# Edge loop rescheduled: segment sums split into two PE stages with a double-buffered partial, early-chunk normalisation and transposes moved

A Trainium2 kernel in raw Bass, reviewed for correctness before it was run.

## The reference

~~~python
import numpy as np
import jax
import jax.numpy as jnp
def _softmax(x, axis=-1):
    return jax.nn.softmax(x, axis=axis)
def _gelu(x):
    return jax.nn.gelu(x, approximate=True)
def _silu(x):
    return jax.nn.silu(x)
def _sigmoid(x):
    return jax.nn.sigmoid(x)
def _layernorm(x, axis=-1, eps=1e-05):
    m = jnp.mean(x, axis=axis, keepdims=True)
    v = jnp.var(x, axis=axis, keepdims=True)
    return (x - m) / jnp.sqrt(v + eps)
def _scatter_add(tgt, idx, src, axis=0):
    return tgt.at[idx].add(src)
def _segment_sum(src, seg, n):
    return jax.ops.segment_sum(src, seg, n)
kernel_name = 'mk_gnn_preln_d1_gnn_r8_18fdc4'
def setup_inputs(seed: int=0):
    np.random.seed(seed)
    _w = jnp.asarray
    def _rec_inputs():
        import jax
        import jax.numpy as jnp
        _gk = jax.random.key(seed)
        x = -8.776e-05 + 1 * jax.random.normal(jax.random.fold_in(_gk, 1), (12500, 128), jnp.float32)
        src = jax.random.randint(jax.random.fold_in(_gk, 2), (400000,), 0, 12500, jnp.int32)
        dst = jnp.minimum((12500 * jax.random.uniform(jax.random.fold_in(_gk, 3), (400000,)) ** 2.0).astype(jnp.int32), 99999)
        _o = jnp.argsort(dst, stable=True)
        src = src[_o]
        dst = dst[_o]
        edge_attr_64 = 0.000167468 + 1.0002 * jax.random.normal(jax.random.fold_in(_gk, 11), (400000, 64), jnp.float32)
        return (x, src, dst, edge_attr_64)
    x, src, dst, edge_attr_64 = _rec_inputs()
    def _L0_gnn_setup():
        import jax, jax.numpy as jnp
        import numpy as np
        N_NODES = 5000
        N_EDGES = 80000
        ATOM_DIM = 128
        BOND_DIM = 64
        HIDDEN = 128
        key = jax.random.key(seed)
        ks = jax.random.split(key, 11)
        x = jax.random.normal(ks[0], (N_NODES, ATOM_DIM), dtype=jnp.float32)
        edge_index = jax.random.randint(ks[1], (2, N_EDGES), 0, N_NODES, dtype=jnp.int64)
        edge_attr = jax.random.normal(ks[2], (N_EDGES, BOND_DIM), dtype=jnp.float32)
        s1 = 1.0 / np.sqrt(ATOM_DIM + BOND_DIM)
        s2 = 1.0 / np.sqrt(HIDDEN)
        s3 = 1.0 / np.sqrt(ATOM_DIM + HIDDEN)
        msg_w1 = jax.random.uniform(ks[3], (ATOM_DIM + BOND_DIM, HIDDEN), minval=-s1, maxval=s1, dtype=jnp.float32)
        msg_b1 = jax.random.uniform(ks[4], (HIDDEN,), minval=-s1, maxval=s1, dtype=jnp.float32)
        msg_w2 = jax.random.uniform(ks[5], (HIDDEN, HIDDEN), minval=-s2, maxval=s2, dtype=jnp.float32)
        msg_b2 = jax.random.uniform(ks[6], (HIDDEN,), minval=-s2, maxval=s2, dtype=jnp.float32)
        upd_w1 = jax.random.uniform(ks[7], (ATOM_DIM + HIDDEN, HIDDEN), minval=-s3, maxval=s3, dtype=jnp.float32)
        upd_b1 = jax.random.uniform(ks[8], (HIDDEN,), minval=-s3, maxval=s3, dtype=jnp.float32)
        upd_w2 = jax.random.uniform(ks[9], (HIDDEN, HIDDEN), minval=-s2, maxval=s2, dtype=jnp.float32)
        upd_b2 = jax.random.uniform(ks[10], (HIDDEN,), minval=-s2, maxval=s2, dtype=jnp.float32)
        return {'x': x, 'edge_index': edge_index, 'edge_attr': edge_attr, 'msg_w1': msg_w1, 'msg_b1': msg_b1, 'msg_w2': msg_w2, 'msg_b2': msg_b2, 'upd_w1': upd_w1, 'upd_b1': upd_b1, 'upd_w2': upd_w2, 'upd_b2': upd_b2}
    _L0_gnn_all = _L0_gnn_setup()
    _L0_gnn_in = {k: v for k, v in _L0_gnn_all.items() if k in ('msg_w1', 'msg_b1', 'msg_w2', 'msg_b2', 'upd_w1', 'upd_b1', 'upd_w2', 'upd_b2')}
    del _L0_gnn_all
    return {'x': x, 'src': src, 'dst': dst, 'edge_attr_64': edge_attr_64, 'L0_gnn_msg_w1': _L0_gnn_in['msg_w1'], 'L0_gnn_msg_b1': _L0_gnn_in['msg_b1'], 'L0_gnn_msg_w2': _L0_gnn_in['msg_w2'], 'L0_gnn_msg_b2': _L0_gnn_in['msg_b2'], 'L0_gnn_upd_w1': _L0_gnn_in['upd_w1'], 'L0_gnn_upd_b1': _L0_gnn_in['upd_b1'], 'L0_gnn_upd_w2': _L0_gnn_in['upd_w2'], 'L0_gnn_upd_b2': _L0_gnn_in['upd_b2']}
def reference(x, src, dst, edge_attr_64, L0_gnn_msg_w1, L0_gnn_msg_b1, L0_gnn_msg_w2, L0_gnn_msg_b2, L0_gnn_upd_w1, L0_gnn_upd_b1, L0_gnn_upd_w2, L0_gnn_upd_b2):
    import jax
    import jax.numpy as jnp
    def _L0_gnn_ref(x, edge_index, edge_attr, msg_w1, msg_b1, msg_w2, msg_b2, upd_w1, upd_b1, upd_w2, upd_b2):
        import jax, jax.numpy as jnp
        import numpy as np
        N_NODES = 5000
        N_EDGES = 80000
        ATOM_DIM = 128
        BOND_DIM = 64
        HIDDEN = 128
        row, col = (edge_index[0], edge_index[1])
        m_in = jnp.concatenate([x[row], edge_attr], axis=1)
        h = jax.nn.relu(m_in @ msg_w1 + msg_b1)
        messages = h @ msg_w2 + msg_b2
        aggregated = jax.ops.segment_sum(messages, col, num_segments=x.shape[0])
        u_in = jnp.concatenate([x, aggregated], axis=1)
        u = jax.nn.relu(u_in @ upd_w1 + upd_b1)
        updated_x = u @ upd_w2 + upd_b2
        return updated_x
    edge_index = jnp.stack([src, dst])
    h = jnp.maximum(_layernorm(x, axis=-1), 0.0)
    x = x + _L0_gnn_ref(h, edge_index, edge_attr_64, L0_gnn_msg_w1, L0_gnn_msg_b1, L0_gnn_msg_w2, L0_gnn_msg_b2, L0_gnn_upd_w1, L0_gnn_upd_b1, L0_gnn_upd_w2, L0_gnn_upd_b2)
    return x
_drawn_inputs = setup_inputs
def setup_inputs(seed=0):
    import zlib
    import numpy as np
    out = dict(_drawn_inputs(seed))
    spreads = {}
    factors = {'L0_gnn_upd_b1': 5.842}
    for name, (base, spread) in spreads.items():
        noise = np.random.default_rng([zlib.crc32(name.encode()), seed]).standard_normal(out[name].shape)
        drawn = base * np.exp(spread * noise) if base else spread * noise
        out[name] = jnp.asarray(drawn.astype(out[name].dtype))
    for name, factor in factors.items():
        out[name] = (out[name] * factor).astype(out[name].dtype)
    return out
~~~

## The kernel before

This version passed the check below.

Parts that the change does not touch are left out, as marked.

~~~python
from contextlib import ExitStack
import concourse.bass as bass
from concourse import mybir
F32 = mybir.dt.float32
I32 = mybir.dt.int32
ALU = mybir.AluOpType
ACT = mybir.ActivationFunctionType
AX_X = mybir.AxisListType.X
P = 128
UNROLL = 5
TILES = 5
CHUNK = TILES * P
WINDOW = 128
WIDE = 256
EARLY = 15
ROWS = 4
EPS = 1e-5
BACK = [1, 2, 2, 2, 2]
BACK_SIX = [2, 2, 2, 2, 2, 2]
CREDIT = 6
def after(step, back=0):
    return step + (CREDIT + 1 - back)
def gnn_layer(nc, x, src, dst_rows, dst_cols, attr, w_src, w_attr, b_msg1, w_msg2_t, b_msg2, w_node, w_agg, b_upd1,
              w_upd2, b_upd2, out):
    N, D = x.shape
    CHUNKS, K_ATTR, _ = attr.shape
    BODIES = (CHUNKS - EARLY) // UNROLL
    NP = N // (ROWS * UNROLL * 5)
    J = N // NP
    GROUPS = J // ROWS
    GBODIES = GROUPS // UNROLL
    BLOCK = UNROLL * ROWS
    WINDOWS = -(-N // WIDE)
    PADDED = max(WINDOWS * WIDE, N - 1 + WINDOW)
    CP = dst_rows.shape[0]
    CUT = [(0, NP // 16 * 16), (NP // 16 * 16, NP)]
    assert D == P and CHUNKS % UNROLL == 0 and EARLY % UNROLL == 0 and EARLY + GROUPS < BODIES and CP * UNROLL == CHUNKS
    assert GROUPS % UNROLL == 0 and GBODIES > 3 and NP <= P and NP * J == N
    table = nc.dram_tensor("table", (N, D), F32, kind="Internal").ap()
    ranges = nc.dram_tensor("ranges", (2, CHUNKS), F32, kind="Internal").ap()
# ... lines 41 to 43 left out
    with ExitStack() as ctx:
        def sb(name, shape, dt=F32):
            return ctx.enter_context(nc.sbuf_tensor(name, shape, dt))
        def ps(name, shape):
            return ctx.enter_context(nc.psum_tensor(name, shape, F32))
        def sem(name):
            return ctx.enter_context(nc.semaphore(name))
# ... lines 51 to 60 left out
        b_msg2_rep = sb("b_msg2_rep", [D, P])
        w_both = w_msg2_t_sb
        bias_both = b_msg2_rep
        identity = sb("identity", [P, P])
        eps = sb("eps", [P, 1])
        x_all = sb("x_all", [NP, J, D])
# ... lines 67 to 79 left out
        span_row = attr_space[K_ATTR:K_ATTR + 1, CHUNK:CHUNK + CHUNKS]
        base_row = attr_space[K_ATTR:K_ATTR + 1, CHUNK + CHUNKS:CHUNK + 2 * CHUNKS].bitcast(I32)
        hidden = sb("hidden", [P, UNROLL, TILES * D])
        space = sb("space", [P, UNROLL * ROWS * D])
        mask = space[:, 0:2 * TILES * WINDOW].rearrange("p (k t w) -> p k t w", k=2, t=TILES)
        mask_wide = space[:, 0:TILES * WIDE].rearrange("p (t w) -> p t w", t=TILES)
        h_early_t = space[:, 2 * CHUNK:3 * CHUNK]
        h_early = space[:, 3 * CHUNK:4 * CHUNK].rearrange("p (t d) -> p t d", t=TILES)
        dst_chunks = attr_space[0:CP, :].bitcast(I32).rearrange("p (k f) -> p k f", k=UNROLL)
        part_space = sb("part_space", [P, WIDE])
        part = part_space[:, 0:WINDOW]
        mask_sum = part_space[:, WINDOW:2 * WINDOW]
        index_early = sb("index_early", [P, EARLY, TILES], I32)
        early = sb("early", [P, EARLY, TILES, D])
        stats_early = sb("stats_early", [P, TILES, 6])
        sum_early = sb("sum_early", [P, TILES])
        gap_early = sb("gap_early", [P, TILES])
        squares_early = sb("squares_early", [P, TILES])
        rstd_early = sb("rstd_early", [P, TILES])
        shift_early = sb("shift_early", [P, TILES])
        stats = part_space[0:NP, 0:BLOCK * 6].rearrange("p (b q) -> p b q", q=6)
        mean_sum = sb("mean_sum", [NP, BLOCK])
        mean_gap = sb("mean_gap", [NP, BLOCK])
# ... lines 103 to 105 left out
        table_out = space[0:NP, :].rearrange("p (k r d) -> p k r d", k=UNROLL, r=ROWS)
        iota_sb = space[:, 0:WIDE]
        h = rows[0:NP, :, 0:ROWS, :]
        h_t = hidden[:, :, 0:ROWS * NP]
        u = h_t
        pre = ps("pre", [P, 2, 1024])
        seg = ps("seg", [P, 2, 512])
        iota_ps = ps("iota_ps", [P, 512])
        spare = ps("spare", [P, 512])
        iota = iota_ps[:, 0:WIDE]
        bank = [pre[:, 0, 0:512], pre[:, 0, 512:1024], pre[:, 1, 0:512], pre[:, 1, 512:1024], iota_ps[:, :]]
        w_loaded = sem("w_loaded")
        w_late_loaded = sem("w_late_loaded")
# ... lines 119 to 138 left out
        scales_made = sem("scales_made")
        h_made = sem("h_made")
        h_turned = sem("h_turned")
        h_t_made = sem("h_t_made")
        table_ready = sem("table_ready")
        update_ready = sem("update_ready")
        table_made = sem("table_made")
        update_made = sem("update_made")
        table_stored = [sem(f"table_stored{k}") for k in range(UNROLL)]
        pool_turns = sem("pool_turns")
# ... lines 149 to 152 left out
        pre_ready = sem("pre_ready")
        summed = sem("summed")
        relued = sem("relued")
        masks_made = sem("masks_made")
        mask_sums_made = sem("mask_sums_made")
        hidden_summed = sem("hidden_summed")
        part_copied = sem("part_copied")
        seg_ready = sem("seg_ready")
        accumulated = sem("accumulated")
        rel_made = sem("rel_made")
        wide_masks = sem("wide_masks")
        wide_ready = sem("wide_ready")
        wide_added = sem("wide_added")
        wide_copied = sem("wide_copied")
        wide_summed = sem("wide_summed")
        x_biased = sem("x_biased")
# ... lines 169 to 177 left out
        early_scales = sem("early_scales")
        early_normal = sem("early_normal")
        early_turned = sem("early_turned")
        early_moved = sem("early_moved")
# ... lines 182 to 185 left out
        W_LOADS = [(w_src_sb[:, :], w_src), (w_node_sb[:, :], w_node), (b_msg1_bc[:, :], b_msg1.to_broadcast([P, D])),
                   (b_upd1_col[:, :], b_upd1)]
        W_LATE = [(w_msg2_t_sb[:, :], w_msg2_t), (b_msg2_col[:, :], b_msg2), (w_agg_sb[:, :], w_agg),
# ... lines 189 to 192 left out
        def _(sp):
# ... lines 194 to 208 left out
            def store_table(i):
                for k in range(UNROLL):
                    g = i * UNROLL + k
                    sp.wait_ge(table_made, after(g))
                    for p, q in CUT:
                        sp.dma_start(table_rows[p:q, bass.ds(g * ROWS, ROWS), :], table_out[p:q, k])\
# ... lines 215 to 224 left out
            sp.dma_start(span_row, ranges[1:2, :]).then_inc(base_loaded, 16)
            def load_chunks(i, n, steps):
                for k in range(UNROLL):
                    c = i * UNROLL + (k + EARLY)
                    sp.wait_ge(summed, after(n + k, steps))
                    sp.dma_start(index[:, k, :], src[bass.ds(c, 1)].rearrange("a p t -> p (a t)"))\
                        .then_inc(index_loaded[k], 16)
                    sp.dma_start(attrs[:, k, :], attr[bass.ds(c, 1)].rearrange("a f e -> f (a e)"))\
                        .then_inc(attr_loaded[k], 16)
            with sp.Fori(0, EARLY) as i:
                load_chunks(i, i * (UNROLL + 1), UNROLL + 1)
                sp.wait_ge(summed, after(i * (UNROLL + 1), 1))
                sp.dma_start(attrs_early, attr[bass.ds(i, 1)].rearrange("a f e -> f (a e)")).then_inc(attr_early_loaded, 16)
            with sp.Fori(EARLY, BODIES) as i:
                load_chunks(i, i * UNROLL + EARLY, UNROLL)
            def store(g, groups):
                sp.wait_ge(o_made, after(g + groups - 1))
                for p, q in CUT:
                    sp.dma_start(out_rows[p:q, bass.ds(g * ROWS, groups * ROWS), :],
# ... lines 244 to 246 left out
            LAST = [3, 1, 1]
# ... lines 248 to 251 left out
        def _(pool):
            pool.memset(identity[:, :], 1.0).then_inc(pool_turns, 1)
            pool.wait_ge(pool_turns, 1)
            pool.affine_select(out=identity[:, :], in_=identity[:, :], compare_op=ALU.is_equal, fill=0.0, base=0,
                               pattern=[[-1, P]], channel_multiplier=1).then_inc(consts_made, 1)
            pool.memset(eps[:, :], EPS).then_inc(consts_made, 1)
            pool.iota(iota_sb, pattern=[[1, WIDE]], base=0, channel_multiplier=0,
                      allow_small_or_imprecise_dtypes=True).then_inc(iota_made, 1)
            pool.wait_ge(index_early_loaded, 16)
            for c in range(EARLY):
# ... lines 262 to 275 left out
        def _(pe):
            pe.wait_ge(w_loaded, 16 * len(W_LOADS))
            pe.wait_ge(consts_made, 2)
            def turn_h(g, k):
                pe.wait_ge(h_made, after(g))
                pe.wait_ge(h_t_made, after(g, BACK[k]))
                for r in range(ROWS):
                    last = pe.transpose(pre[:, k % 2, r * NP:(r + 1) * NP], h[:, k, r, :], identity[0:NP, 0:NP])
                last.then_inc(h_turned, 1)
            def node_products(g, k):
                pe.wait_ge(h_t_made, after(g))
                pe.wait_ge(table_made, after(g, BACK[k]))
                for r in range(ROWS):
                    last = pe.matmul(seg[0:NP, k % 2, r * D:(r + 1) * D], h_t[:, k, r * NP:(r + 1) * NP],
                                     w_src_sb[:, :], start=True, stop=True)
                last.then_inc(table_ready, 1)
                pe.wait_ge(update_made, after(g, BACK[k]))
                pe.matmul(pre[:, k % 2, 512:512 + ROWS * NP], w_node_sb[:, :], h_t[:, k, :],
                          start=True, stop=True).then_inc(update_ready, 1)
            def node_groups(i, last):
                for k in range(UNROLL):
                    if not last or k + 1 < UNROLL:
                        turn_h(i * UNROLL + (k + 1), (k + 1) % UNROLL)
                    node_products(i * UNROLL + k, k)
            turn_h(0, 0)
            with pe.Fori(0, GBODIES - 1) as i:
                node_groups(i, False)
            node_groups(GBODIES - 1, True)
            pe.wait_ge(w_late_loaded, 16 * len(W_LATE))
            pe.wait_ge(b_rep_made, 1)
            pe.matmul(spare[:, 0:D], w_msg2_t_sb[:, :], w_agg_sb[:, :], start=True, stop=True)
            pe.matmul(spare[:, D:2 * D], b_msg2_rep[:, :], w_agg_sb[:, :], start=True, stop=True).then_inc(prod_ready, 1)
            def attr_products(i, n, k, back):
                pe.wait_ge(attr_loaded[k], i * 16 + 16)
                pe.wait_ge(summed, after(n + k, back[k]))
                for t in range(TILES):
                    last = pe.matmul(pre[:, k % 2, t * D:(t + 1) * D], attrs[:, k, t * P:(t + 1) * P],
                                     w_attr_sb[0:K_ATTR, :], start=True, stop=True)
                last.then_inc(pre_ready, 1)
            def early_products(i, n):
                pe.wait_ge(attr_early_loaded, i * 16 + 16)
                pe.wait_ge(early_moved, i * 2 + 2)
                pe.wait_ge(summed, after(n + UNROLL, 2))
                for t in range(TILES):
                    pe.matmul(pre[:, UNROLL % 2, t * D:(t + 1) * D], attrs_early[:, t * P:(t + 1) * P],
                              w_attr_sb[K_ATTR:, :], start=True, stop=False)
                    last = pe.matmul(pre[:, UNROLL % 2, t * D:(t + 1) * D], h_early_t[:, t * P:(t + 1) * P],
                                     w_src_sb[:, :], start=False, stop=True)
                last.then_inc(pre_ready, 1)
            def turn_early(i, k):
                if k == 2:
                    pe.wait_ge(early_normal, i + 1)
                    for t in range(TILES - 1):
                        last = pe.transpose(spare[:, t * P:(t + 1) * P], h_early[:, t, :], identity[:, :])
                    last.then_inc(early_turned, 1)
                if k == 3:
                    pe.wait_ge(early_moved, i * 2 + 1)
                    pe.transpose(spare[:, 0:P], h_early[:, TILES - 1, :], identity[:, :]).then_inc(early_turned, 1)
            def hidden_slot(k):
                return k if k < UNROLL else 2
            def segment_sums(n, k):
                pe.wait_ge(masks_made, n + (k + 1))
                pe.wait_ge(relued, n + (k + 1))
                pe.wait_ge(part_copied, after(n + k, 1))
                for t in range(TILES):
                    last = pe.matmul(seg[:, 0, 0:WINDOW], hidden[:, hidden_slot(k), t * D:(t + 1) * D],
                                     mask[:, k % 2, t, :], start=(t == 0), stop=(t == TILES - 1))
                last.then_inc(hidden_summed, 1)
                pe.wait_ge(mask_sums_made, n + (k + 1))
                pe.wait_ge(accumulated, after(n + k, 1))
                pe.matmul(seg[:, 1, 0:WINDOW], bias_both[:, :], mask_sum, start=True, stop=False)
                pe.wait_ge(part_copied, after(n + k))
                pe.matmul(seg[:, 1, 0:WINDOW], w_both[:, :], part, start=False, stop=True).then_inc(seg_ready, 1)
            def wide_sums(n, k):
                with pe.Fori(0, WINDOWS) as w:
                    pe.wait_ge(relued, n + (k + 1))
                    pe.wait_ge(wide_masks, (n + k) * WINDOWS + w + 1)
                    for t in range(TILES):
                        last = pe.matmul(seg[:, 0, 0:WIDE], hidden[:, hidden_slot(k), t * D:(t + 1) * D],
                                         mask_wide[:, t, :], start=(t == 0), stop=(t == TILES - 1))
                    last.then_inc(wide_summed, 1)
                    for t in range(TILES):
                        pe.matmul(seg[:, 1, 0:WIDE], bias_both[:, :], mask_wide[:, t, :], start=(t == 0), stop=False)
                    pe.wait_ge(wide_copied, (n + k) * WINDOWS + w + 1)
                    pe.matmul(seg[:, 1, 0:WIDE], w_both[:, :], part_space[:, :], start=False, stop=True)\
                        .then_inc(wide_ready, 1)
            def edge_steps(i, n, steps, wide):
                back = BACK if steps == UNROLL else BACK_SIX
                for k in range(steps):
                    if k < UNROLL:
                        attr_products(i, n, k, back)
                    else:
                        early_products(i, n)
                    if wide:
                        wide_sums(n, k)
                    elif k > 0:
                        segment_sums(n, k - 1)
                    if steps > UNROLL:
                        turn_early(i, k)
                if not wide:
                    segment_sums(n, steps - 1)
            def edge_loops(wide):
                with pe.Fori(0, EARLY) as i:
                    edge_steps(i, i * (UNROLL + 1), UNROLL + 1, wide)
                with pe.Fori(EARLY, BODIES) as i:
                    edge_steps(i, i * UNROLL + EARLY, UNROLL, wide)
            pe.wait_ge(both_made, 2)
            pe.wait_ge(update_made, after(GROUPS - 1))
            pe.wait_ge(span_known, 1)
            span = pe.value_load(span_int[0:1, 0:1], min_val=0, max_val=N)
            with pe.If(span < WINDOW):
                edge_loops(wide=False)
            with pe.Else():
                edge_loops(wide=True)
            with pe.Fori(0, GBODIES) as i:
                for k in range(UNROLL):
                    g = i * UNROLL + k
                    pe.wait_ge(u_relued, after(g))
                    pe.wait_ge(o_made, after(g, UNROLL))
                    for r in range(ROWS):
                        last = pe.matmul(bank[k][0:NP, r * D:(r + 1) * D], u[:, k, r * NP:(r + 1) * NP], w_upd2_sb[:, :],
                                         start=True, stop=True)
                    last.then_inc(o_ready, 1)
        @block.scalar
        def _(act):
            for k in range(UNROLL):
                j = k * ROWS
                act.dma_start(x_all[CUT[1][0]:NP, j:j + ROWS, :], x_rows[CUT[1][0]:NP, j:j + ROWS, :]).then_inc(x_loaded[k], 16)
            for tile, source in W_LOADS:
                act.dma_start(tile, source).then_inc(w_loaded, 16)
            for credited in (h_made, u_relued, update_made, update_ready, h_turned, seg_ready, o_ready):
                act.sem_inc(credited, CREDIT)
            act.wait_ge(consts_made, 2)
            act.activation(rstd_early[:, 0:1], eps[:, :], ACT.Sqrt)
            def deviation(i):
                act.wait_ge(stats_made, i + 1)
                act.sem_inc(act_turns, 1)
                j = i * BLOCK
                act.activation(rstd[:, bass.ds(j, BLOCK)], squares[:, :], ACT.Sqrt,
                               scale=1.0 / D, bias=eps[0:NP, :]).then_inc(deviation_made, 1)
            def normalise(g, k):
                act.wait_ge(h_turned, after(g, UNROLL))
                act.sem_inc(act_turns, 1)
                for r in range(ROWS):
                    j = g * ROWS + r
                    last = act.activation(h[:, k, r, :], x_all[:, bass.ds(j, 1), :].rearrange("p a d -> p (a d)"),
                                          ACT.Relu, scale=rstd[:, bass.ds(j, 1)], bias=shift[:, bass.ds(j, 1)])
                last.then_inc(h_made, 1)
            def update_out(g, k):
                act.wait_ge(update_ready, after(g))
                act.sem_inc(act_turns, 1)
                act.activation(update[:, 0:N].rearrange("f (p j) -> f j p", j=J)[:, bass.ds(g * ROWS, ROWS), :],
                               pre[:, k % 2, 512:512 + ROWS * NP].rearrange("f (r p) -> f r p", r=ROWS), ACT.Identity,
                               bias=b_upd1_col[:, :]).then_inc(update_made, 1)
            def node_groups(i, last):
                for k in range(UNROLL):
                    if not last or k + 2 < UNROLL:
                        if k + 2 == UNROLL:
                            act.wait_ge(scales_made, i + 2)
                            act.sem_inc(act_turns, 1)
                        normalise(i * UNROLL + (k + 2), (k + 2) % UNROLL)
                    if not last and k == 2:
                        deviation(i + 1)
                    update_out(i * UNROLL + k, k)
# ... lines 440 to 443 left out
            act.wait_ge(w_loaded, 16 * len(W_LOADS))
            with act.Fori(0, GBODIES - 1) as i:
                node_groups(i, False)
            node_groups(GBODIES - 1, True)
            def relu_hidden(n, k):
                slot = k if k < UNROLL else 2
                act.wait_ge(summed, after(n + k))
                act.activation(hidden[:, slot, :], hidden[:, slot, :], ACT.Relu).then_inc(relued, 1)
            def early_h(i, k):
                if k == 0:
                    act.wait_ge(early_squares, i + 1)
                    act.activation(rstd_early[:, :], squares_early[:, :], ACT.Sqrt, scale=1.0 / D, bias=eps[:, :])\
                        .then_inc(early_deviation, 1)
                if k == 1:
                    act.wait_ge(early_scales, i + 1)
                    act.sem_inc(act_turns, 1)
                    for t in range(TILES):
                        last = act.activation(h_early[:, t, :], early[:, bass.ds(i, 1), t, :].rearrange("p a d -> p (a d)"),
                                              ACT.Relu, scale=rstd_early[:, t:t + 1], bias=shift_early[:, t:t + 1])
                    last.then_inc(early_normal, 1)
            with act.Fori(0, EARLY) as i:
                for k in range(UNROLL + 1):
                    relu_hidden(i * (UNROLL + 1), k)
# ... lines 467 to 472 left out
            with act.Fori(0, GBODIES) as i:
                for k in range(UNROLL):
                    g = i * UNROLL + k
                    act.wait_ge(o_ready, after(g, UNROLL))
                    act.sem_inc(act_turns, 1)
                    act.activation(u[:, k].rearrange("f (r p) -> f r p", r=ROWS),
                                   update[:, 0:N].rearrange("f (p j) -> f j p", j=J)[:, bass.ds(g * ROWS, ROWS), :],
                                   ACT.Relu).then_inc(u_relued, 1)
        @block.vector
        def _(dve):
            for credited in (summed, part_copied, accumulated, h_t_made, table_made, o_made):
                dve.sem_inc(credited, CREDIT)
            dve.wait_ge(iota_made, 1)
            dve.tensor_copy(iota, iota_sb).then_inc(iota_moved, 1)
            dve.memset(update[:, N:PADDED], 0.0)
            def bound(row, op, k):
                dve.tensor_reduce(bounds[:, row, k:k + 1], dst_chunks[:, k, :], AX_X, op).then_inc(bounds_made, 1)
            def join_bounds():
                dve.wait_ge(bounds_made, 2 * UNROLL)
                dve.tensor_tensor(bounds[:, 2, :], bounds[:, 1, :], bounds[:, 0, :], ALU.subtract).then_inc(bounds_made, 1)
            def statistics(i, k):
                for r in range(ROWS):
                    j = (i * UNROLL + k) * ROWS + r
                    last = dve.bn_stats(stats[:, k * ROWS + r, :],
                                        x_all[:, bass.ds(j, 1), :].rearrange("p a d -> p (a d)"))
                last.then_inc(stats_taken, 1)
            def join_statistics(i):
                dve.wait_ge(stats_taken, i * UNROLL + UNROLL)
# ... lines 501 to 516 left out
            def h_t_out(g, k):
                dve.wait_ge(h_turned, after(g))
                dve.wait_ge(update_ready, after(g, UNROLL))
                dve.tensor_copy(h_t[:, k, :], pre[:, k % 2, 0:ROWS * NP]).then_inc(h_t_made, 1)
            def table_rows_out(i, k, first):
                if not first:
                    dve.wait_ge(table_stored[k], i * (16 * len(CUT)))
                dve.wait_ge(table_ready, i * UNROLL + (k + 1))
                dve.tensor_tensor(table_out[:, k], seg[0:NP, k % 2, :].rearrange("p (r d) -> p r d", r=ROWS),
                                  b_msg1_bc[0:NP, :].unsqueeze(1).to_broadcast([NP, ROWS, D]), ALU.add)\
                    .then_inc(table_made, 1)
            def node_groups(i, more, first=False, bound_op=None):
                between = {0: (1, 3), 1: (1, 4), 2: (2, 0), 3: (2, 1), 4: (2, 2)}
                for k in range(UNROLL):
# ... lines 531 to 533 left out
                    if more >= ahead:
                        if first and k == 2:
                            dve.wait_ge(x_block_loaded[1], 16 * len(CUT))
                        statistics(i + ahead, group)
                        if k == 1:
                            join_statistics(i + 1)
                    if bound_op is not None:
                        bound(0 if bound_op == ALU.min else 1, bound_op, k)
                    table_rows_out(i, k, first)
                    if more > 0 and k == 2:
                        scales(i + 1)
            for k in range(UNROLL):
# ... lines 546 to 553 left out
            h_t_out(0, 0)
            node_groups(0, 2, first=True)
            dve.wait_ge(x_block_loaded[2], 16 * len(CUT))
            with dve.Fori(1, GBODIES - 2) as i:
# ... lines 558 to 575 left out
            def sum_rows(i, n, k):
                dve.wait_ge(pre_ready, n + (k + 1))
                if k < UNROLL:
                    dve.wait_ge(gathered[k], i * (16 * TILES) + 16 * TILES)
                    dve.tensor_tensor(hidden[:, k, :], pre[:, k % 2, 0:TILES * D],
                                      rows[:, k].rearrange("p t d -> p (t d)"), ALU.add).then_inc(summed, 1)
                else:
                    dve.tensor_tensor(hidden[:, 2, :].rearrange("p (t d) -> p t d", t=TILES),
                                      pre[:, k % 2, 0:TILES * D].rearrange("p (t d) -> p t d", t=TILES),
                                      b_msg1_bc[:, :].unsqueeze(1).to_broadcast([P, TILES, D]), ALU.add)\
                        .then_inc(summed, 1)
            def early_rows(i, k):
                if k == 0:
                    for t in range(TILES):
                        last = dve.bn_stats(stats_early[:, t, :], early[:, bass.ds(i, 1), t, :].rearrange("p a d -> p (a d)"))
                    last.then_inc(early_stats, 1)
                    dve.wait_ge(early_stats, i + 1)
                    _, mean_e, squares_e, _, mean_o, squares_o = (stats_early[:, :, q] for q in range(6))
                    dve.tensor_tensor(sum_early[:, :], mean_e, mean_o, ALU.add).then_inc(early_joined, 1)
                    dve.tensor_tensor(gap_early[:, :], mean_e, mean_o, ALU.subtract).then_inc(early_joined, 1)
                    dve.tensor_tensor(squares_early[:, :], squares_e, squares_o, ALU.add).then_inc(early_joined, 1)
                    dve.wait_ge(early_joined, i * 4 + 3)
                    dve.tensor_tensor(gap_early[:, :], gap_early[:, :], gap_early[:, :], ALU.mult).then_inc(early_joined, 1)
                    dve.wait_ge(early_joined, i * 4 + 4)
                    dve.scalar_tensor_tensor(squares_early[:, :], gap_early[:, :], D / 4.0, squares_early[:, :],
                                             ALU.mult, ALU.add).then_inc(early_squares, 1)
                if k == 1:
                    dve.wait_ge(early_deviation, i + 1)
                    dve.reciprocal(rstd_early[:, :], rstd_early[:, :]).then_inc(early_rstd, 1)
                    dve.wait_ge(early_rstd, i + 1)
                    dve.scalar_tensor_tensor(shift_early[:, :], sum_early[:, :], -0.5, rstd_early[:, :],
                                             ALU.mult, ALU.mult).then_inc(early_scales, 1)
                if k == 3:
                    dve.wait_ge(early_turned, i * 2 + 1)
                    dve.tensor_copy(h_early_t[:, 0:(TILES - 1) * P], spare[:, 0:(TILES - 1) * P]).then_inc(early_moved, 1)
                if k == 4:
                    dve.wait_ge(early_turned, i * 2 + 2)
                    dve.tensor_copy(h_early_t[:, (TILES - 1) * P:TILES * P], spare[:, 0:P]).then_inc(early_moved, 1)
            def make_masks(c, n, k, back):
                dve.wait_ge(seg_ready, after(n + k, back[k]))
                dve.tensor_tensor(mask[:, k % 2], iota[:, 0:WINDOW].unsqueeze(1).to_broadcast([P, TILES, WINDOW]),
                                  dst_rel[:, bass.ds(c, 1), :].rearrange("p a t -> p (a t)").unsqueeze(2)
                                  .to_broadcast([P, TILES, WINDOW]), ALU.is_equal).then_inc(masks_made, 1)
            def sum_masks(n, k):
                dve.wait_ge(masks_made, n + (k + 1))
                dve.wait_ge(seg_ready, after(n + k, 1))
                dve.tensor_reduce(mask_sum, mask[:, k % 2].rearrange("p t w -> p w t"), AX_X, ALU.add)\
                    .then_inc(mask_sums_made, 1)
            def accumulate(c, n, k):
                dve.wait_ge(hidden_summed, n + (k + 1))
                dve.wait_ge(seg_ready, after(n + k, 1))
                dve.tensor_copy(part, seg[:, 0, 0:WINDOW]).then_inc(part_copied, 1)
                base = dve.value_load(base_row[0:1, bass.ds(c, 1)], min_val=0, max_val=N - 1)
                dve.wait_ge(seg_ready, after(n + k))
                dve.wait_ge(accumulated, after(n + k, 1))
                columns = update[:, bass.ds(base, WINDOW)]
                dve.tensor_tensor(columns, seg[:, 1, 0:WINDOW], columns, ALU.add).then_inc(accumulated, 1)
            def accumulate_wide(c, n, k):
                dve.tensor_scalar(rel[:, :], dst_rel[:, bass.ds(c, 1), :].rearrange("p a t -> p (a t)"),
                                  base_bc[:, bass.ds(c, 1)], None, ALU.add).then_inc(rel_made, 1)
                with dve.Fori(0, WINDOWS) as w:
                    m = (n + k) * WINDOWS + w
                    dve.wait_ge(rel_made, m + n + (k + 1))
                    dve.tensor_tensor(mask_wide, iota.unsqueeze(1).to_broadcast([P, TILES, WIDE]),
                                      rel[:, :].unsqueeze(2).to_broadcast([P, TILES, WIDE]), ALU.is_equal)\
                        .then_inc(wide_masks, 1)
                    dve.wait_ge(wide_masks, m + 1)
                    dve.tensor_scalar(rel[:, :], rel[:, :], -float(WIDE), None, ALU.add).then_inc(rel_made, 1)
                    dve.wait_ge(wide_summed, m + 1)
                    dve.tensor_copy(part_space[:, :], seg[:, 0, 0:WIDE]).then_inc(wide_copied, 1)
                    dve.wait_ge(wide_ready, m + 1)
                    columns = update[:, bass.ds(w * WIDE, WIDE)]
                    dve.tensor_tensor(columns, seg[:, 1, 0:WIDE], columns, ALU.add).then_inc(wide_added, 1)
                    dve.wait_ge(wide_added, m + 1)
            def edge_steps(i, n, steps, wide):
                back = BACK if steps == UNROLL else BACK_SIX
                def chunk(k):
                    return i * UNROLL + (k + EARLY) if k < UNROLL else i
                for k in range(steps):
                    if not wide:
                        make_masks(chunk(k), n, k, back)
                    sum_rows(i, n, k)
                    if wide:
                        accumulate_wide(chunk(k), n, k)
                    else:
                        if k > 0:
                            accumulate(chunk(k - 1), n, k - 1)
                        sum_masks(n, k)
                    if steps > UNROLL:
                        early_rows(i, k)
                if not wide:
                    accumulate(chunk(steps - 1), n, steps - 1)
            def edge_loops(wide):
                with dve.Fori(0, EARLY) as i:
                    edge_steps(i, i * (UNROLL + 1), UNROLL + 1, wide)
                with dve.Fori(EARLY, EARLY + GROUPS) as i:
                    rows_g = x_all[:, bass.ds((i - EARLY) * ROWS, ROWS), :]
                    dve.tensor_tensor(rows_g, rows_g, b_upd2_bc[0:NP, :].unsqueeze(1).to_broadcast([NP, ROWS, D]), ALU.add)\
                        .then_inc(x_biased, 1)
                    edge_steps(i, i * UNROLL + EARLY, UNROLL, wide)
                with dve.Fori(EARLY + GROUPS, BODIES) as i:
                    edge_steps(i, i * UNROLL + EARLY, UNROLL, wide)
            dve.wait_ge(h_made, after(GROUPS - 1))
            dve.wait_ge(prod_ready, 1)
            dve.tensor_copy(w_both[:, :], spare[:, 0:D]).then_inc(both_made, 1)
            dve.tensor_copy(bias_both[:, :], spare[:, D:2 * D]).then_inc(both_made, 1)
            dve.wait_ge(update_made, after(GROUPS - 1))
            dve.wait_ge(span_known, 1)
            dve.wait_ge(iota_moved, 1)
# ... lines 685 to 688 left out
            span = dve.value_load(span_int[0:1, 0:1], min_val=0, max_val=N)
            with dve.If(span < WINDOW):
                edge_loops(wide=False)
            with dve.Else():
                edge_loops(wide=True)
            dve.drain().then_inc(edges_done, 1)
            dve.wait_ge(x_biased, GROUPS)
            with dve.Fori(0, GBODIES) as i:
                for k in range(UNROLL):
                    g = i * UNROLL + k
                    rows_g = x_all[:, bass.ds(g * ROWS, ROWS), :]
                    dve.wait_ge(o_ready, after(g))
                    dve.tensor_tensor(rows_g, bank[k][0:NP, :].rearrange("p (r d) -> p r d", r=ROWS), rows_g, ALU.add)\
                        .then_inc(o_made, 1)
def kernel(x, src, dst, edge_attr_64, L0_gnn_msg_w1, L0_gnn_msg_b1, L0_gnn_msg_w2, L0_gnn_msg_b2, L0_gnn_upd_w1,
           L0_gnn_upd_b1, L0_gnn_upd_w2, L0_gnn_upd_b2):
# ... lines 705 to 721 left out
    }
    nc = bacc.Bacc("TRN2", target_bir_lowering=False, num_devices=1)
    arrays = {"in_" + name: np.ascontiguousarray(a) for name, a in arrays.items()}
    args = {name[3:]: nc.dram_tensor(name, a.shape, mybir.dt.from_np(a.dtype), kind="ExternalInput").ap()
            for name, a in arrays.items()}
    out = nc.dram_tensor("out", (n, d), F32, kind="ExternalOutput").ap()
# ... lines 728 to 730 left out
~~~

## The change

The per-chunk segment sum is split so that TensorE no longer waits within one step for VectorE's copy of the hidden sums. `hidden_sums` trails the products by one chunk and `update_sums` by two, with `part` double buffered and the mask reduction moved one chunk later. The early chunks' normalisation chain is spread over more steps. All five of their transposes now go in one batch into the free half of `pre`, so a single copy replaces two.

~~~diff
--- before.py
+++ after.py
@@ -85,11 +85,12 @@
         mask_wide = space[:, 0:TILES * WIDE].rearrange("p (t w) -> p t w", t=TILES)
         h_early_t = space[:, 2 * CHUNK:3 * CHUNK]
         h_early = space[:, 3 * CHUNK:4 * CHUNK].rearrange("p (t d) -> p t d", t=TILES)
         dst_chunks = attr_space[0:CP, :].bitcast(I32).rearrange("p (k f) -> p k f", k=UNROLL)
-        part_space = sb("part_space", [P, WIDE])
-        part = part_space[:, 0:WINDOW]
-        mask_sum = part_space[:, WINDOW:2 * WINDOW]
+        part_space = sb("part_space", [P, 3 * WINDOW])
+        part = part_space[:, 0:2 * WINDOW].rearrange("p (k w) -> p k w", k=2)
+        mask_sum = part_space[:, 2 * WINDOW:3 * WINDOW]
+        part_wide = part_space[:, 0:WIDE]
         index_early = sb("index_early", [P, EARLY, TILES], I32)
         early = sb("early", [P, EARLY, TILES, D])
         stats_early = sb("stats_early", [P, TILES, 6])
         sum_early = sb("sum_early", [P, TILES])
@@ -313,40 +314,38 @@
                                      w_attr_sb[0:K_ATTR, :], start=True, stop=True)
                 last.then_inc(pre_ready, 1)
             def early_products(i, n):
                 pe.wait_ge(attr_early_loaded, i * 16 + 16)
-                pe.wait_ge(early_moved, i * 2 + 2)
+                pe.wait_ge(early_moved, i + 1)
                 pe.wait_ge(summed, after(n + UNROLL, 2))
                 for t in range(TILES):
                     pe.matmul(pre[:, UNROLL % 2, t * D:(t + 1) * D], attrs_early[:, t * P:(t + 1) * P],
                               w_attr_sb[K_ATTR:, :], start=True, stop=False)
                     last = pe.matmul(pre[:, UNROLL % 2, t * D:(t + 1) * D], h_early_t[:, t * P:(t + 1) * P],
                                      w_src_sb[:, :], start=False, stop=True)
                 last.then_inc(pre_ready, 1)
-            def turn_early(i, k):
-                if k == 2:
-                    pe.wait_ge(early_normal, i + 1)
-                    for t in range(TILES - 1):
-                        last = pe.transpose(spare[:, t * P:(t + 1) * P], h_early[:, t, :], identity[:, :])
-                    last.then_inc(early_turned, 1)
-                if k == 3:
-                    pe.wait_ge(early_moved, i * 2 + 1)
-                    pe.transpose(spare[:, 0:P], h_early[:, TILES - 1, :], identity[:, :]).then_inc(early_turned, 1)
+            def turn_early(i, n):
+                pe.wait_ge(early_normal, i + 1)
+                pe.wait_ge(summed, after(n + 3))
+                for t in range(TILES):
+                    last = pe.transpose(pre[:, 1, t * P:(t + 1) * P], h_early[:, t, :], identity[:, :])
+                last.then_inc(early_turned, 1)
             def hidden_slot(k):
                 return k if k < UNROLL else 2
-            def segment_sums(n, k):
+            def hidden_sums(n, k):
                 pe.wait_ge(masks_made, n + (k + 1))
                 pe.wait_ge(relued, n + (k + 1))
                 pe.wait_ge(part_copied, after(n + k, 1))
                 for t in range(TILES):
                     last = pe.matmul(seg[:, 0, 0:WINDOW], hidden[:, hidden_slot(k), t * D:(t + 1) * D],
                                      mask[:, k % 2, t, :], start=(t == 0), stop=(t == TILES - 1))
                 last.then_inc(hidden_summed, 1)
-                pe.wait_ge(mask_sums_made, n + (k + 1))
+            def update_sums(n, k):
+                pe.wait_ge(part_copied, after(n + k))
+                pe.wait_ge(mask_sums_made, after(n + k))
                 pe.wait_ge(accumulated, after(n + k, 1))
-                pe.matmul(seg[:, 1, 0:WINDOW], bias_both[:, :], mask_sum, start=True, stop=False)
-                pe.wait_ge(part_copied, after(n + k))
-                pe.matmul(seg[:, 1, 0:WINDOW], w_both[:, :], part, start=False, stop=True).then_inc(seg_ready, 1)
+                pe.matmul(seg[:, 1, 0:WINDOW], w_both[:, :], part[:, k % 2, :], start=True, stop=False)
+                pe.matmul(seg[:, 1, 0:WINDOW], bias_both[:, :], mask_sum, start=False, stop=True).then_inc(seg_ready, 1)
             def wide_sums(n, k):
                 with pe.Fori(0, WINDOWS) as w:
                     pe.wait_ge(relued, n + (k + 1))
                     pe.wait_ge(wide_masks, (n + k) * WINDOWS + w + 1)
@@ -356,25 +355,30 @@
                     last.then_inc(wide_summed, 1)
                     for t in range(TILES):
                         pe.matmul(seg[:, 1, 0:WIDE], bias_both[:, :], mask_wide[:, t, :], start=(t == 0), stop=False)
                     pe.wait_ge(wide_copied, (n + k) * WINDOWS + w + 1)
-                    pe.matmul(seg[:, 1, 0:WIDE], w_both[:, :], part_space[:, :], start=False, stop=True)\
+                    pe.matmul(seg[:, 1, 0:WIDE], w_both[:, :], part_wide, start=False, stop=True)\
                         .then_inc(wide_ready, 1)
             def edge_steps(i, n, steps, wide):
                 back = BACK if steps == UNROLL else BACK_SIX
                 for k in range(steps):
                     if k < UNROLL:
                         attr_products(i, n, k, back)
                     else:
                         early_products(i, n)
+                    if steps > UNROLL and k == 4:
+                        turn_early(i, n)
                     if wide:
                         wide_sums(n, k)
-                    elif k > 0:
-                        segment_sums(n, k - 1)
-                    if steps > UNROLL:
-                        turn_early(i, k)
+                    else:
+                        if k >= 1:
+                            hidden_sums(n, k - 1)
+                        if k >= 2:
+                            update_sums(n, k - 2)
                 if not wide:
-                    segment_sums(n, steps - 1)
+                    hidden_sums(n, steps - 1)
+                    update_sums(n, steps - 2)
+                    update_sums(n, steps - 1)
             def edge_loops(wide):
                 with pe.Fori(0, EARLY) as i:
                     edge_steps(i, i * (UNROLL + 1), UNROLL + 1, wide)
                 with pe.Fori(EARLY, BODIES) as i:
@@ -402,9 +406,9 @@
                 j = k * ROWS
                 act.dma_start(x_all[CUT[1][0]:NP, j:j + ROWS, :], x_rows[CUT[1][0]:NP, j:j + ROWS, :]).then_inc(x_loaded[k], 16)
             for tile, source in W_LOADS:
                 act.dma_start(tile, source).then_inc(w_loaded, 16)
-            for credited in (h_made, u_relued, update_made, update_ready, h_turned, seg_ready, o_ready):
+            for credited in (h_made, u_relued, update_made, update_ready, h_turned, hidden_summed, seg_ready, o_ready):
                 act.sem_inc(credited, CREDIT)
             act.wait_ge(consts_made, 2)
             act.activation(rstd_early[:, 0:1], eps[:, :], ACT.Sqrt)
             def deviation(i):
@@ -449,13 +453,13 @@
                 slot = k if k < UNROLL else 2
                 act.wait_ge(summed, after(n + k))
                 act.activation(hidden[:, slot, :], hidden[:, slot, :], ACT.Relu).then_inc(relued, 1)
             def early_h(i, k):
-                if k == 0:
+                if k == 2:
                     act.wait_ge(early_squares, i + 1)
                     act.activation(rstd_early[:, :], squares_early[:, :], ACT.Sqrt, scale=1.0 / D, bias=eps[:, :])\
                         .then_inc(early_deviation, 1)
-                if k == 1:
+                if k == 3:
                     act.wait_ge(early_scales, i + 1)
                     act.sem_inc(act_turns, 1)
                     for t in range(TILES):
                         last = act.activation(h_early[:, t, :], early[:, bass.ds(i, 1), t, :].rearrange("p a d -> p (a d)"),
@@ -479,9 +483,9 @@
                                    update[:, 0:N].rearrange("f (p j) -> f j p", j=J)[:, bass.ds(g * ROWS, ROWS), :],
                                    ACT.Relu).then_inc(u_relued, 1)
         @block.vector
         def _(dve):
-            for credited in (summed, part_copied, accumulated, h_t_made, table_made, o_made):
+            for credited in (summed, mask_sums_made, part_copied, accumulated, h_t_made, table_made, o_made):
                 dve.sem_inc(credited, CREDIT)
             dve.wait_ge(iota_made, 1)
             dve.tensor_copy(iota, iota_sb).then_inc(iota_moved, 1)
             dve.memset(update[:, N:PADDED], 0.0)
@@ -588,8 +592,9 @@
                 if k == 0:
                     for t in range(TILES):
                         last = dve.bn_stats(stats_early[:, t, :], early[:, bass.ds(i, 1), t, :].rearrange("p a d -> p (a d)"))
                     last.then_inc(early_stats, 1)
+                if k == 1:
                     dve.wait_ge(early_stats, i + 1)
                     _, mean_e, squares_e, _, mean_o, squares_o = (stats_early[:, :, q] for q in range(6))
                     dve.tensor_tensor(sum_early[:, :], mean_e, mean_o, ALU.add).then_inc(early_joined, 1)
                     dve.tensor_tensor(gap_early[:, :], mean_e, mean_o, ALU.subtract).then_inc(early_joined, 1)
@@ -598,34 +603,33 @@
                     dve.tensor_tensor(gap_early[:, :], gap_early[:, :], gap_early[:, :], ALU.mult).then_inc(early_joined, 1)
                     dve.wait_ge(early_joined, i * 4 + 4)
                     dve.scalar_tensor_tensor(squares_early[:, :], gap_early[:, :], D / 4.0, squares_early[:, :],
                                              ALU.mult, ALU.add).then_inc(early_squares, 1)
-                if k == 1:
+                if k == 2:
                     dve.wait_ge(early_deviation, i + 1)
                     dve.reciprocal(rstd_early[:, :], rstd_early[:, :]).then_inc(early_rstd, 1)
                     dve.wait_ge(early_rstd, i + 1)
                     dve.scalar_tensor_tensor(shift_early[:, :], sum_early[:, :], -0.5, rstd_early[:, :],
                                              ALU.mult, ALU.mult).then_inc(early_scales, 1)
-                if k == 3:
-                    dve.wait_ge(early_turned, i * 2 + 1)
-                    dve.tensor_copy(h_early_t[:, 0:(TILES - 1) * P], spare[:, 0:(TILES - 1) * P]).then_inc(early_moved, 1)
                 if k == 4:
-                    dve.wait_ge(early_turned, i * 2 + 2)
-                    dve.tensor_copy(h_early_t[:, (TILES - 1) * P:TILES * P], spare[:, 0:P]).then_inc(early_moved, 1)
+                    dve.wait_ge(early_turned, i + 1)
+                    dve.tensor_copy(h_early_t, pre[:, 1, 0:TILES * P]).then_inc(early_moved, 1)
             def make_masks(c, n, k, back):
-                dve.wait_ge(seg_ready, after(n + k, back[k]))
+                dve.wait_ge(hidden_summed, after(n + k, back[k]))
+                dve.wait_ge(mask_sums_made, after(n + k, back[k]))
                 dve.tensor_tensor(mask[:, k % 2], iota[:, 0:WINDOW].unsqueeze(1).to_broadcast([P, TILES, WINDOW]),
                                   dst_rel[:, bass.ds(c, 1), :].rearrange("p a t -> p (a t)").unsqueeze(2)
                                   .to_broadcast([P, TILES, WINDOW]), ALU.is_equal).then_inc(masks_made, 1)
             def sum_masks(n, k):
                 dve.wait_ge(masks_made, n + (k + 1))
                 dve.wait_ge(seg_ready, after(n + k, 1))
                 dve.tensor_reduce(mask_sum, mask[:, k % 2].rearrange("p t w -> p w t"), AX_X, ALU.add)\
                     .then_inc(mask_sums_made, 1)
+            def copy_sums(n, k, back):
+                dve.wait_ge(hidden_summed, after(n + k))
+                dve.wait_ge(seg_ready, after(n + k, back[k]))
+                dve.tensor_copy(part[:, k % 2, :], seg[:, 0, 0:WINDOW]).then_inc(part_copied, 1)
             def accumulate(c, n, k):
-                dve.wait_ge(hidden_summed, n + (k + 1))
-                dve.wait_ge(seg_ready, after(n + k, 1))
-                dve.tensor_copy(part, seg[:, 0, 0:WINDOW]).then_inc(part_copied, 1)
                 base = dve.value_load(base_row[0:1, bass.ds(c, 1)], min_val=0, max_val=N - 1)
                 dve.wait_ge(seg_ready, after(n + k))
                 dve.wait_ge(accumulated, after(n + k, 1))
                 columns = update[:, bass.ds(base, WINDOW)]
@@ -641,9 +645,9 @@
                         .then_inc(wide_masks, 1)
                     dve.wait_ge(wide_masks, m + 1)
                     dve.tensor_scalar(rel[:, :], rel[:, :], -float(WIDE), None, ALU.add).then_inc(rel_made, 1)
                     dve.wait_ge(wide_summed, m + 1)
-                    dve.tensor_copy(part_space[:, :], seg[:, 0, 0:WIDE]).then_inc(wide_copied, 1)
+                    dve.tensor_copy(part_wide, seg[:, 0, 0:WIDE]).then_inc(wide_copied, 1)
                     dve.wait_ge(wide_ready, m + 1)
                     columns = update[:, bass.ds(w * WIDE, WIDE)]
                     dve.tensor_tensor(columns, seg[:, 1, 0:WIDE], columns, ALU.add).then_inc(wide_added, 1)
                     dve.wait_ge(wide_added, m + 1)
@@ -654,17 +658,23 @@
                 for k in range(steps):
                     if not wide:
                         make_masks(chunk(k), n, k, back)
                     sum_rows(i, n, k)
+                    if steps > UNROLL:
+                        early_rows(i, k)
                     if wide:
                         accumulate_wide(chunk(k), n, k)
                     else:
-                        if k > 0:
-                            accumulate(chunk(k - 1), n, k - 1)
-                        sum_masks(n, k)
-                    if steps > UNROLL:
-                        early_rows(i, k)
+                        if k >= 1:
+                            copy_sums(n, k - 1, back)
+                        if k >= 2:
+                            accumulate(chunk(k - 2), n, k - 2)
+                        if k >= 1:
+                            sum_masks(n, k - 1)
                 if not wide:
+                    copy_sums(n, steps - 1, back)
+                    accumulate(chunk(steps - 2), n, steps - 2)
+                    sum_masks(n, steps - 1)
                     accumulate(chunk(steps - 1), n, steps - 1)
             def edge_loops(wide):
                 with dve.Fori(0, EARLY) as i:
                     edge_steps(i, i * (UNROLL + 1), UNROLL + 1, wide)
~~~

## The check

The check is the build for the chip, then a run in the instruction-level simulator with its race detector on. The run must end, and the outputs must be finite and agree with the reference within bounds. The ways it can end:

A. it passes
B. a data race: two accesses to the same memory (SBUF, PSUM or DRAM) that nothing orders, a PSUM bank conflict among them
C. a semaphore race: a wait that different increments can meet, or an increment or clear that is not ordered with a wait and can change what the wait sees
D. deadlock or hang: instructions wait on each other for ever, whether the build finds the cycle, the simulator stops, or the run times out
E. NaN or inf turns up in an output or on the way
F. wrong values: finite, but they differ from the reference by more than the check allows
G. a read of memory that was never written or still holds another tile's data, or an access out of bounds
H. the build refuses the kernel: no space, an operand or instruction that the hardware rules do not allow, or a check of the builder such as low-precision accumulation
I. the chip stops the program with an error

## The review, before the run

Notation for step k of a body: A is the products, T the early transposes, H `hidden_sums`, U `update_sums`. M is `make_masks`, S `sum_rows`, E `early_rows`, C `copy_sums`, SM `sum_masks`, Acc `accumulate`, R the relu.

**Order and deadlock (six-step body)**
- PE: A0; A1 H0; A2 H1 U0; A3 H2 U1; A4 T H3 U2; A5 H4 U3; H5 U4 U5.
- DVE: M0 S0 E0; M1 S1 E1 C0 SM0; M2 S2 E2 C1 Acc0 SM1; and so on to M5 S5 C4 Acc3 SM4; C5 Acc4 SM5 Acc5.
- U0 needs C0, SM0 and Acc(-1), all issued on DVE before Acc0 waits for U0.
- SM1 needs U0, which Acc0 has already waited for.
- In the tail, SM5 needs U4, which needs C4 and SM4. U5 then needs C5, SM5 and Acc4. No cycle.
- The five-step body has the same shape.

**Early chain**
- S1, then E1 `early_squares`; R2, then the Sqrt; E2 `early_scales`; R3, then the normalise; T; E4; A5.
- E2 waits for ACT's Sqrt behind R2, and S2 precedes E2 on DVE. T sits after A4 and needs only S3 and ACT's k=3 work. No cycle.

**`pre[:, 1]`, the new home of the transposes**
- S3 is its last reader, and `pe.wait_ge(summed, after(n + 3))` means n+10 = 6 + (n+4), exact.
- A4 and S4 use `pre[:, 0]`, which is other banks.
- A5 overwrites it after `early_moved >= i + 1`, which E4 increments once per trip.
- The next A1 waits for S5 (back 2). Each 128-column transpose stays within one bank.

**`h_early`, `h_early_t`, statistics**
- ACT's rewrite of `h_early` follows `early_scales`, which follows the previous E4, which waited for the previous T.
- E4's rewrite of `h_early_t` follows S5 of the trip before, hence A5.
- `rstd_early` and `squares_early` are ordered by the same chain. E1 still waits `early_stats`.

**`part` slots**
- C(k) writes slot k%2 after `seg_ready, after(n + k, back[k])`, so U(k-2) is done.
- In five-step bodies k=4 and the next k=0 share slot 0; `BACK[0]` is 1, which covers it.

**`mask` and `mask_sum`**
- M(k) no longer waits for `seg_ready`, but the two readers of the mask, H and SM, are both waited for with `back[k]`.
- `mask_sum` is single: SM(k) waits for U(k-1), and U(k) waits `mask_sums_made, after(n + k)`.

**`seg` banks**
- H(k) waits `part_copied` of k-1 and U(k) waits `accumulated` of k-1, so no bank is written while it is read.
- Each U group is start=True then start=False, back to back.

**`hidden`**
- S5 reuses slot 2 after C2 has waited for H2. The next body's S2 follows C5, hence H5.

**Semaphore credits**
- `hidden_summed` is credited on ACT and `mask_sums_made` on DVE. Every wait on them shown now uses `after`.
- The ACT credit with PE increments matches `seg_ready`, already in the passing version. The credits precede PE's increments through `h_made`.
- `early_turned` and `early_moved` are now one per trip, waited as i+1.

**Wide path**
- `part_wide` keeps columns 0:256. T precedes `wide_sums(4)` on PE and E4 precedes `accumulate_wide` on DVE, so it does not block.
- Expected degrees are at least about 16, so a 640-edge chunk spans at most about 40 nodes and the narrow branch runs.

**Numerics**
- The two addends of the update sum are swapped, which is harmless in fp32. Chunk indices k-2 and steps-1 match their masks.

**SBUF, the place that deserves the least trust**
- `part_space` grows by 512 bytes per partition.
- Large tensors: `x_all` 51,200; `update` 50,508; `early` 38,400; `hidden`, rows and attrs 12,800 each; destinations 12,500; `space` 10,240; bases 2,500; weights and identity about 5,100.
- With small tensors, and with declarations outside the excerpt inferred from use, the new total is about 212,200 bytes before padding. The Trainium skill's SBUF page leaves about 208 KiB, or 212,992 bytes.
- Padding to 32 bytes adds roughly 400 bytes. It appears to fit, narrowly, and the excerpt cannot settle it.

Chances: A 84%, B 4%, C 2%, D 2%, E 0.5%, F 1.5%, G 0.5%, H 5%, I 0.5%.
Forecast: A.

## The result

The version passed the check.

## An earlier try

An earlier version of this change failed with a data race:

~~~text
RaceCondition: Single-core race (core 0)
WRITE(space) without proper synchronization with prior op READ(space) which is DVE instruction #221, but this WRITE is only synchronized with DVE instructions through #218.
Prior Instruction I-3044 : DVE TensorReduce wait:S[seg_ready]>=R[DVE_tmp_3004] out=[dt.float32@part_space_set+256:[[384, 128], [1, 128]]] in=[dt.float32@space_set:[[2560, 128], [1, 128], [128, 5]]] op=AluOpType.add axis=AxisListType.X  update:S[mask_sums_made]++1
Current Instruction I-3046 : DVE TensorTensor out=[dt.float32@space_set:[[2560, 128], [1, 640]]] in=[dt.float32@iota_ps_set:[[512, 128], [0, 5], [1, 128]], dt.float32@dst_rel_set:R[DVE_tmp_3053][[3125, 128], [1, 5], [0, 128]]] op=AluOpType.is_equal  update:S[masks_made]++1
~~~

From that version to this one:

~~~diff
--- before.py
+++ after.py
@@ -335,19 +335,19 @@
                 pe.wait_ge(masks_made, n + (k + 1))
                 pe.wait_ge(relued, n + (k + 1))
                 pe.wait_ge(part_copied, after(n + k, 1))
                 for t in range(TILES):
                     last = pe.matmul(seg[:, 0, 0:WINDOW], hidden[:, hidden_slot(k), t * D:(t + 1) * D],
                                      mask[:, k % 2, t, :], start=(t == 0), stop=(t == TILES - 1))
                 last.then_inc(hidden_summed, 1)
             def update_sums(n, k):
                 pe.wait_ge(part_copied, after(n + k))
-                pe.wait_ge(mask_sums_made, n + (k + 1))
+                pe.wait_ge(mask_sums_made, after(n + k))
                 pe.wait_ge(accumulated, after(n + k, 1))
                 pe.matmul(seg[:, 1, 0:WINDOW], w_both[:, :], part[:, k % 2, :], start=True, stop=False)
                 pe.matmul(seg[:, 1, 0:WINDOW], bias_both[:, :], mask_sum, start=False, stop=True).then_inc(seg_ready, 1)
             def wide_sums(n, k):
                 with pe.Fori(0, WINDOWS) as w:
                     pe.wait_ge(relued, n + (k + 1))
                     pe.wait_ge(wide_masks, (n + k) * WINDOWS + w + 1)
                     for t in range(TILES):
                         last = pe.matmul(seg[:, 0, 0:WIDE], hidden[:, hidden_slot(k), t * D:(t + 1) * D],
@@ -478,19 +478,19 @@
                 for k in range(UNROLL):
                     g = i * UNROLL + k
                     act.wait_ge(o_ready, after(g, UNROLL))
                     act.sem_inc(act_turns, 1)
                     act.activation(u[:, k].rearrange("f (r p) -> f r p", r=ROWS),
                                    update[:, 0:N].rearrange("f (p j) -> f j p", j=J)[:, bass.ds(g * ROWS, ROWS), :],
                                    ACT.Relu).then_inc(u_relued, 1)
         @block.vector
         def _(dve):
-            for credited in (summed, part_copied, accumulated, h_t_made, table_made, o_made):
+            for credited in (summed, mask_sums_made, part_copied, accumulated, h_t_made, table_made, o_made):
                 dve.sem_inc(credited, CREDIT)
             dve.wait_ge(iota_made, 1)
             dve.tensor_copy(iota, iota_sb).then_inc(iota_moved, 1)
             dve.memset(update[:, N:PADDED], 0.0)
             def bound(row, op, k):
                 dve.tensor_reduce(bounds[:, row, k:k + 1], dst_chunks[:, k, :], AX_X, op).then_inc(bounds_made, 1)
             def join_bounds():
                 dve.wait_ge(bounds_made, 2 * UNROLL)
                 dve.tensor_tensor(bounds[:, 2, :], bounds[:, 1, :], bounds[:, 0, :], ALU.subtract).then_inc(bounds_made, 1)
@@ -609,18 +609,19 @@
                     dve.reciprocal(rstd_early[:, :], rstd_early[:, :]).then_inc(early_rstd, 1)
                     dve.wait_ge(early_rstd, i + 1)
                     dve.scalar_tensor_tensor(shift_early[:, :], sum_early[:, :], -0.5, rstd_early[:, :],
                                              ALU.mult, ALU.mult).then_inc(early_scales, 1)
                 if k == 4:
                     dve.wait_ge(early_turned, i + 1)
                     dve.tensor_copy(h_early_t, pre[:, 1, 0:TILES * P]).then_inc(early_moved, 1)
             def make_masks(c, n, k, back):
                 dve.wait_ge(hidden_summed, after(n + k, back[k]))
+                dve.wait_ge(mask_sums_made, after(n + k, back[k]))
                 dve.tensor_tensor(mask[:, k % 2], iota[:, 0:WINDOW].unsqueeze(1).to_broadcast([P, TILES, WINDOW]),
                                   dst_rel[:, bass.ds(c, 1), :].rearrange("p a t -> p (a t)").unsqueeze(2)
                                   .to_broadcast([P, TILES, WINDOW]), ALU.is_equal).then_inc(masks_made, 1)
             def sum_masks(n, k):
                 dve.wait_ge(masks_made, n + (k + 1))
                 dve.wait_ge(seg_ready, after(n + k, 1))
                 dve.tensor_reduce(mask_sum, mask[:, k % 2].rearrange("p t w -> p w t"), AX_X, ALU.add)\
                     .then_inc(mask_sums_made, 1)
             def copy_sums(n, k, back):
~~~

## Which parts matter

Each of these was run through the same check:

- the change without its part at lines 645 to 667 (from `dve.tensor_copy(part_space[:, :], seg[:, 0, 0:WIDE]).then_inc(wide_cop`) of the kernel before: was refused by the build ("AssertionError: tensor_copy free size mismatch: AP[0] has 384 elements per partition, AP[1] has 256 elements per partition /   line 697, in _: edge_loops(wide=True) /   line 674, in edge_loops: edge_steps(i, i * (UNROLL + 1), UNROLL + 1, wide)")

## Why

The pass covers the build, ordering and values on the branch that ran. One place is decided by an earlier try and one by a part left out. The others below are read from the code.

**Reuse of a mask slot (decided by the earlier try).** `mask` has two slots and two readers: the matmuls of `hidden_sums` and the reduction in `sum_masks`. In the passing kernel before, `make_masks` waited on `seg_ready`. The second product of `segment_sums` raised it after waiting on `mask_sums_made`, so one wait covered both readers.

The change waits on `hidden_summed` instead, which says nothing about the reduction. The new DVE order ends step k with `sum_masks(n, k - 1)`, and step k+1 opens with `make_masks` for the same slot. With only the `hidden_summed` wait the checker reported the `is_equal` write against the TensorReduce: "only synchronized with DVE instructions through #218", while the read is "#221". Code order on one engine was not accepted as ordering.

The version that passed adds `dve.wait_ge(mask_sums_made, after(n + k, back[k]))`. With back 2 this is n+k+5 = 6 + (n+k-1), so chunks through n+k-2 are reduced. That is the last user of the slot.

**The credit that goes with it.** That wait asks for 5 at step 0, before any reduction. `mask_sums_made` therefore joined the DVE credit list (6), and the wait in `update_sums` became `after(n + k)`.
- Without the credit, DVE would stop at its first `make_masks`, ahead of the `sum_masks` that would raise the count (not run).
- With the credit and the old `n + (k + 1)`, the wait for the first chunk asks for 1 while 6 is already there, so nothing would hold the bias product back until `mask_sum` is written (not run).
- `hidden_summed` follows the same rule: credited on ACT, waited with `after` in `make_masks` and `copy_sums`.

**`part` and `mask_sum`.** `copy_sums` of a chunk comes before DVE has waited for the previous chunk's `update_sums`, so with one `part` slot and no added wait it could be overwritten while still read (not run). Two slots and `seg_ready, after(n + k, back[k])` cover it. `mask_sum` stays single because `sum_masks` waits `seg_ready, after(n + k, 1)`.

**Transposes in `pre[:, 1]`.** The last reader before them is `sum_rows` of k=3. `attr_products` of k=4 waits only n+9 = 6 + (n+3), which stops at k=2. `pe.wait_ge(summed, after(n + 3))` asks n+10 = 6 + (n+4) and covers k=3. `early_normal` probably covers it too, since `relu_hidden` of k=3 waits for the same count, but the call of `early_h` is in lines left out. `early_products` overwrites those columns after `early_moved, i + 1`.

**`seg` banks.** `hidden_sums` waits for the previous `part_copied`, and `update_sums` for the previous `accumulated`, so neither bank is written while DVE reads it.

**`part_space` at 384 columns.** Every full-width use had to become `part_wide`. Leaving out lines 645 to 667 was refused with "AP[0] has 384 elements per partition, AP[1] has 256". That part also holds the reordered DVE steps, about which this refusal says nothing.

**Not settled.** A 640-edge chunk of these inputs should span at most about 40 nodes, so the narrow branch should be the one that ran. The wide branch is traced by the build, but nothing shows its ordering executed. The build shows that SBUF fits, not by how much. No run isolates the moved early steps, the `part` slots or the `summed` wait before the transposes.

## On a chip

The pass leaves open timing effects on silicon and the wide branch. The Trainium skill's PSUM page says that two engines on one bank and quadrant at once raise an error and mostly spoil the reads, so the waits around `pre[:, 1]` and `seg` matter there too. By reading the code those waits are complete; no chip run is shown, nor any timing to say whether the new schedule is faster.

## The review in hindsight

The forecast was right. The step that the runs bear on most directly was the mask line: "M(k) no longer waits for `seg_ready`, but the two readers of the mask, H and SM, are both waited for with `back[k]`." It lists every reader of the buffer after the wait was replaced. The earlier try shows that leaving out the second reader is a data race.

The credit check was the other needed step: "Every wait on them shown now uses `after`." It matches what the earlier version had to change in `update_sums`.

One real weakness is the ranking. The mask line gave no numbers, though it is a tight reuse in the new order: the write comes right after the reduction of the same slot. The least trust went to SBUF space instead, which was a fair doubt given the lines left out, and the build has closed it. The line on `part_wide` was also right that it keeps columns 0:256, and the refused run shows that the wide copy needs this; that run says nothing about the line's claim that the wide path does not block.

## What to carry to other kernels

When a wait is replaced by one on an earlier stage, list every reader that the old wait covered through a chain, and check that the new waits cover each of them. Include readers on the same engine: the race detector did not accept code order between a DVE reduction and the next DVE write to its input. When a semaphore gains a starting credit, move every wait on it to the credited count, and when a buffer grows, check every full-width use of it and narrow those that meant the old width.
